# A change to a kernel

A Trainium2 kernel in raw Bass. Each change is traced through the code before it is run; then its result is given, and at the end why.

## The inputs

The reference program's inputs, by name, type and shape:

~~~text
L0_attn_x: float32 [8, 512, 128]
L0_attn_W_attn: float32 [128, 384]
L0_attn_W_proj: float32 [128, 128]
L0_ffn_router_w: float32 [128, 8]
L0_ffn_w1: float32 [8, 128, 512]
L0_ffn_w2: float32 [8, 512, 128]
L0_c: float32 [8, 128]
L0_wmod: float32 [128, 768]
L1_attn_w_in: float32 [128, 384]
L1_attn_w_gate: float32 [128, 256]
L1_attn_b_gate: float32 [256]
L1_attn_amplitudes: float32 [16, 21]
L1_attn_sharpness: float32 [16, 21]
L1_attn_offsets: float32 [16, 21]
L1_ffn_g1: float32 [128]
L1_ffn_Wq: float32 [128, 128]
L1_ffn_Wdkv: float32 [128, 64]
L1_ffn_Wuk: float32 [64, 128]
L1_ffn_Wuv: float32 [64, 128]
L1_ffn_Wo: float32 [128, 128]
L1_ffn_g2: float32 [128]
L1_ffn_gate_w: float32 [128, 8]
L1_ffn_w1: float32 [8, 128, 256]
L1_ffn_w2: float32 [8, 256, 128]
L1_c: float32 [8, 128]
L1_wmod: float32 [128, 768]
~~~

## The kernel

This version passes the check below. Parts that the changes do not touch are left out, as marked.

~~~python
import concourse.bass as bass
from concourse import mybir
from contextlib import ExitStack
from dataclasses import dataclass
FP32 = mybir.dt.float32
BF16 = mybir.dt.bfloat16
INT32 = mybir.dt.int32
ALU = mybir.AluOpType
ACT = mybir.ActivationFunctionType
AX = mybir.AxisListType
P = 128
B = 8
T = 512
TT = T // P
C = 128
H = 16
HD = C // H
G = H // 4
NL = 64
SEG = T // NL
PAIRS = H // 2
N_ITER = 6
E = 8
# ... lines 24 to 37 left out
        self.eng, self.sem, self.base, self.links, self.turn, self.n = eng, sem, base, links, turn, 0
    def link(self, ins, passed=None):
        self.n += 1
        ins.then_inc(self.sem, 1)
        if self.turn is None:
            self.eng.wait_ge(self.sem, self.base + self.n)
        elif passed is None:
            self.eng.wait_ge(self.sem, self.turn * self.links + (self.base + self.n))
        else:
            wait_apart(self.eng, self.sem, self.turn * self.links + (self.base + self.n), passed)
    def done(self):
        assert self.n == self.links, ("links", self.n, self.links)
def bc(ap, shape):
    return ap.to_broadcast(shape)
# ... lines 52 to 54 left out
def adaln_kernel(nc, L0_attn_x, L0_attn_W_attn, L0_attn_W_proj, L0_ffn_router_w, L0_ffn_w1, L0_ffn_w2,
# ... lines 56 to 59 left out
    bias_dram = nc.dram_tensor("bias_dram", (H, 2 * T), FP32, kind="Internal").ap()
    slots_in = nc.dram_tensor("slots_in", (E * CAP, C), FP32, kind="Internal").ap()
    slots_out = nc.dram_tensor("slots_out", (E * CAP, C), FP32, kind="Internal").ap()
# ... lines 63 to 65 left out
    mods_dram = nc.dram_tensor("mods_dram", (2 * 4, B, C), FP32, kind="Internal").ap()
# ... lines 67 to 80 left out
        gate_keep = sb("gate_keep", [P, B * TT])
# ... lines 82 to 98 left out
NV_BANK = 7
NT_BUFS = 6
# ... lines 101 to 119 left out
    for name, k, at in PRODUCTS:
# ... lines 121 to 124 left out
    return sorted(found, key=lambda what: what[0] not in TURNS)
def product_slots():
    slots, freed, count = {}, {}, {True: 0, False: 0}
    for m in range(FIRST_PHASE, END_PHASE):
        for what in products(m):
# ... lines 130 to 135 left out
    b, off = divmod(m - at, PHASES)
    return b if off == 0 and 0 <= b < B else None
def layer0_phase(nc, sb_, sem, ps, x_sb, ident, half, mod_col, mods_dram, bias_dram, gate_keep, slot_all, slots_in,
                 parts_dram, marks_dram, x, W_attn, W_proj, router_w, c0, wmod0, c1, wmod1, amplitudes, sharpness, offsets):
    local = ExitStack()
    with local:
# ... lines 142 to 158 left out
        mean_var = [sb(f"mean_var{n}", [P, TT, 2]) for n in range(2)]
        var_eps = [sb(f"var_eps{n}", [P, TT]) for n in range(2)]
        rstd = [sb(f"rstd{n}", [P, TT]) for n in range(2)]
        xn = sb("xn", [P, TT, C])
# ... lines 163 to 165 left out
        qk = sb("qk", [P, 2, T])
        parts = sb("parts", [P, 2, 3, T], BF16)
# ... lines 168 to 178 left out
        KT = sb("KT", [P, PAIRS, NL])
        AV_first = sb("AV_first", [P, PAIRS, 2, NL])
        AV = sb("AV", [P, 2, PAIRS, 2, NL])
        X = sb("X", [P, PAIRS, NL])
# ... lines 183 to 190 left out
        Z = sb("Z", [P, PAIRS, NL])
# ... lines 192 to 199 left out
        before = sb("before", [P, TT + 1, E])
        count = sb("count", [P, TT, E])
# ... lines 202 to 213 left out
        NT = sb("NT", [P, NT_BUFS, TT, P])
# ... lines 215 to 224 left out
        LT = sb("LT", [P, PAIRS, T])
# ... lines 226 to 259 left out
        var_ready = [sem("var_ready0"), sem("var_ready1")]
        rstd_ready = [sem("rstd_ready0"), sem("rstd_ready1")]
# ... lines 262 to 301 left out
        def x_tile(b, t):
            return x_sb[:, b * TT + t, :]
        def x_rows(b):
            return x_sb[:, b * TT:(b + 1) * TT, :]
# ... lines 306 to 425 left out
                def scaled(half_):
                    n = slice(4 * half_, 4 * half_ + 4)
                    pool.wait_ge(gauss_ready, half_ + 1)
                    nc.gpsimd.tensor_tensor(gauss[:, n], gauss[:, n], bc(amp[:].unsqueeze(1), [P, 4, H * KG]),
                                            ALU.mult).then_inc(gauss_scaled, 1)
# ... lines 431 to 748 left out
                def link(ins):
                    chain.n += 1
                    ins.then_inc(ny_order, 1)
                def linked():
                    if chain.n:
                        dve.wait_ge(ny_order, chain.n)
                def statistics(n, b):
                    if n == 0:
                        dve.wait_ge(x_loaded[b], 16)
                    for t in range(TT):
                        last = nc.vector.bn_stats(stats[n][:, t, :], x_tile(b, t))
                    link(last)
                def variance(n):
                    linked()
                    for t in range(TT):
                        last = nc.vector.bn_aggr(mean_var[n][:, t, :], stats[n][:, t, :])
                    link(last)
                    linked()
                    nc.vector.tensor_scalar_add(var_eps[n][:], mean_var[n][:, :, 1], LN_EPS).then_inc(var_ready[n], 1)
                def normalised(n, b, dst):
                    dve.wait_ge(rstd_ready[n], b + 1)
                    for t in range(TT):
                        last = nc.vector.tensor_scalar(dst[:, t, :], x_tile(b, t), mean_var[n][:, t, 0:1], rstd[n][:, t:t + 1],
                                                       ALU.subtract, ALU.mult)
                    return last
                def split(b, s, part):
                    if part == 0:
                        wait_freed(dve, NY_SLOT["q" if s == 0 else "k", b, 0])
                        if b:
                            dve.wait_ge(lm_parts_ready, b)
                        nc.vector.tensor_reduce(lm[:, s, :], qk[:, s, :].rearrange("p (l n) -> p l n", n=SEG), AX.X,
                                                ALU.add).then_inc(lm_summed[s], 1)
                    if part == 1:
                        if b:
                            dve.wait_ge(parts_stored[s], 16 * b)
                        link(nc.vector.tensor_copy(parts[:, s, 0, :], qk[:, s, :]))
                        linked()
                        link(nc.vector.tensor_tensor(qk[:, s, :], qk[:, s, :], parts[:, s, 0, :], ALU.subtract))
                    if part == 2:
                        linked()
                        nc.vector.tensor_copy(parts[:, s, 1, :], qk[:, s, :]).then_inc(last_part[s], 1)
# ... lines 790 to 1020 left out
def expert_programs(nc, sb_, sem, ps, ident, strips, bias_dram, slots_in, slots_out, experts_stored, strips_loaded, w1, w2):
# ... lines 1022 to 1067 left out
    def tensor(pe):
        def turn(e):
# ... lines 1070 to 1099 left out
    def vector(dve):
        def turned(e):
# ... lines 1102 to 1114 left out
TILES = H * TT
# ... lines 1116 to 1123 left out
PRE_OF = {b - 1: b for b in range(1, B)}
MID_OF = {b + 1: b for b in range(B)}
PARTS = [(0, 0), (0, 1)] + [p for b in range(2, B) for p in ((0, b), (1, b - 2))] + [(1, B - 2), (1, B - 1)]
PART_NO = {p: n for n, p in enumerate(PARTS)}
# ... lines 1128 to 1131 left out
GROUPS = ((0, 1), (2, 3), (4, 5))
DENSE = (B - 2, B - 1)
ROUTED = B - len(DENSE)
# ... lines 1135 to 1139 left out
def turned_step(a, c):
    return begin(a, c) + (T_LAG, B_LAG)[a] + more(a, c // TILES)
# ... lines 1142 to 1144 left out
    return begin(a, GROUP * k) + OUT_AT[a] + more(a, k // 4)
def divide_step(a, k):
    return out_step(a, k) + (5 if a == 0 else 4 if k // 4 > ROUTED - 2 else 7)
# ... lines 1148 to 1155 stand in the diff
DENSE_STAGES = dict(wo=1, add=3, square=4, power=5, scale=7, turn=10, logits=12, top0=15, top1=16, gap=18,
                    combine=20, first=18, each=6, second=2, tanh=1, mul=2, ye=9, half=2, sum=2)
LAST_STAGES = dict(wo=0, add=1, square=2, power=3, scale=4, turn=5, logits=7, top0=9, top1=9, gap=10,
                   combine=11, first=8, each=2, second=0, tanh=1, mul=1, ye=3, half=0, sum=2)
GROUP_OF = {b: g for g, batches in enumerate(GROUPS) for b in batches}
REGION = [T * len(batches) for batches in GROUPS]
REGION_BASE = [E * sum(REGION[:g]) for g in range(len(GROUPS))]
REGION_ROWS = E * sum(REGION)
PAIRS_OF = [(2 * T * len(batches) // P + E) // 2 for batches in GROUPS]
MOST = 2 * max(PAIRS_OF)
# ... lines 1166 to 1172 left out
    places, last = {}, {}
    for n, (_, at) in enumerate(BLOCK_PAIRS):
        slot = n % W_BUFS if n < WIDE_FROM else (n - WIDE_FROM + W_BUFS) % (2 * W_BUFS)
        past = last.setdefault(slot, [])
        before = past[-1] if past else None
# ... lines 1178 to 1181 left out
WEIGHTS = weight_places()
CLEAR_AT = (56, 130, 184, 248, 312)
TABLE_AT = TILES + 56
COMBINE = {0: (483, 2), 1: (507, 2), 2: (556, 2), 3: (594, 4), 4: (642, 1), 5: (660, 1)}
COMBINE_ADD, COMBINE_DONE = 9, 10
def combine_step(b, stage):
    first, every = COMBINE[b]
    return first + {"row": 0, "add": (2 * TT - 1) * every + COMBINE_ADD, "done": (2 * TT - 1) * every + COMBINE_DONE}[stage]
def routing(b):
# ... lines 1191 to 1196 stand in the diff
    p = dense(b)
    return p["first"] + p["each"] * e + p["second"] * f
# ... lines 1199 to 1205 left out
STEPS = MOE_START[B - 1] + dense_done(B - 1) + 1
# ... lines 1207 to 1224 left out
def scatter_at(m):
    found = []
    for b in range(ROUTED):
        part, off = divmod(m - MOE_START[b] - routing(b)["scatter"], SCATTER_EVERY[b])
# ... lines 1229 to 1231 left out
def gather_at(m):
    found = []
    for b, (first, every) in COMBINE.items():
        part, off = divmod(m - first, every)
# ... lines 1236 to 1250 left out
def stack_loads():
# ... lines 1252 to 1254 left out
    for m, a, k in sorted(steps):
# ... lines 1256 to 1258 left out
        past.append((a, k))
        if a == 1:
# ... lines 1261 to 1271 stand in the diff
VARIANCES = {what: n for n, (_, what) in enumerate(sorted(VARIANCE_AT))}
COMBINED = sorted(COMBINE, key=COMBINE.get)
X_DONE = [b for _, b in sorted([(combine_step(b, "add"), b) for b in COMBINE] + [
    (MOE_START[b] + dense_done(b), b) for b in DENSE])]
def keys(a, q):
    return T if a == 0 else (q + 1) * P
def turns():
    at = {m: [] for m in range(-1, STEPS)}
# ... lines 1280 to 1283 left out
    for k in range(4 * B):
        at[begin(1, GROUP * (k + 1)) + MX_AT + more(1, k // 4) // 2].append(("mx", k))
    for a in range(2):
        for k in range(4 * B):
            at[out_step(a, k) + 2].append(("O", (a, k)))
        for b in range(B):
            at[turn_step(a, b)].append(("turn", (a, b)))
    for s, b in MID_OF.items():
# ... lines 1292 to 1298 stand in the diff
        for stage, name in (("wo", "wo"), ("turn", "xf"), ("logits", "lg")) + ((("count", "ct"),) if b < ROUTED else ()):
            at[MOE_START[b] + p[stage]].append((name, b))
    for n, (_, first) in enumerate(BLOCK_PAIRS):
        at[first + PAIR_STAGES["turn"]].append(("bx", n))
        at[first + PAIR_STAGES["out"]].append(("by", n))
    return at
TURNS_AT = turns()
SLOT = {what: n for n, what in enumerate(what for m in range(-1, STEPS) for what in TURNS_AT[m])}
XN_TURNS = sorted((c, what) for what, c in SLOT.items() if what[0] in ("xp", "xm"))
XN_BEFORE = {what: before for (_, what), (before, _) in zip(XN_TURNS[1:], XN_TURNS)}
# ... lines 1309 to 1317 left out
        for what in [w for w in todo if w[0] == "T"] + hidden + [w for w in todo if w[0] != "T"]:
# ... lines 1319 to 1340 left out
    for what in OUTS:
# ... lines 1342 to 1345 left out
def layer1_phase(nc, sb_, sem, ps, x_sb, ident, half, mod_col, mods_dram, bias_dram, parts_dram, gate_keep,
                 slot_all, slots_in, slots_out, rows_dram, placed_dram, table_dram, ex_w1, ex_w2, w_in, w_gate, b_gate, g1, Wq, Wdkv, Wuk, Wuv, Wo, g2, gate_w, w1, w2, out):
    local = ExitStack()
    with local:
# ... lines 1350 to 1368 left out
        y0 = sb("y0", [P, TT, C])
        v_aug = [[sb(f"v_aug{a}{n}", [P, TT, H, VW]) for n in range(2)] for a in range(2)]
        gb0_now = sb("gb0_now", [P, C])
        mid_rows = sb("mid_rows", [P, 3, C])
# ... lines 1373 to 1383 left out
        experts = expert_programs(nc, sb_, sem, ps, ident, strips, bias_dram, slots_in, slots_out, experts_stored,
                                  strips_loaded, ex_w1, ex_w2)
        stats = [sb(f"l1_stats{n}", [P, TT, 6]) for n in range(2)]
        mean_var = [sb(f"l1_mean_var{n}", [P, TT, 2]) for n in range(2)]
        var_eps = [sb(f"l1_var_eps{n}", [P, TT]) for n in range(4)]
        rstd = [sb(f"l1_rstd{n}", [P, TT]) for n in range(4)]
        xn = sb("l1_xn", [P, TT, C])
# ... lines 1391 to 1411 left out
        qk = sb("l1_qk", [P, 2, T])
        parts = sb("l1_parts", [P, 2, 3, T], BF16)
# ... lines 1414 to 1427 left out
        xf = sb("l1_xf", [P, TT, C])
        y_tok = sb("y_tok", [P, 2, TT, C])
        gates = sb("gates", [P, B, 2, TT])
        chosen = sb("chosen", [P, len(GROUPS[0]), 2, TT, E])
        both = sb("both", [P, len(GROUPS[0]), TT, E], BF16)
# ... lines 1433 to 1448 left out
        plan = sb("plan", [P, 2, 2, MOST], INT32)
# ... lines 1450 to 1454 left out
        gathered = sem("gathered")
        var_ready = sem("l1_var_ready")
# ... lines 1457 to 1462 stand in the diff
        parts_stored = sem("l1_parts_stored")
        stacked = [sem(f"l1_stacked{n}") for n in range(STACK_BUFS)]
# ... lines 1465 to 1469 left out
        turned = sem("turned")
# ... lines 1471 to 1502 left out
        second_part = sem("l1_second_part")
# ... lines 1504 to 1508 left out
        def x_tile(b, t):
            return x_sb[:, b * TT + t, :]
        def x_rows(b):
            return x_sb[:, b * TT:(b + 1) * TT, :]
        def h_of(b):
            return h_tok[:, b % 3]
        def turned_keys(k):
            return (PT_even, PT_odd)[k % 2][:, :, 0:T - k * P]
        def wait_turned(eng, what):
            eng.wait_ge(turned, SLOT[what] + 1)
        def wait_moved(eng, what):
            eng.wait_ge(moved, SLOT[what] + 1)
        with nc.Block() as block:
            @block.sync
            def _(sp):
# ... lines 1524 to 1562 left out
                def stack_up(a, k):
# ... lines 1564 to 1569 left out
                    for r in range(2):
                        for n in range(3):
                            rows = [[H * T, HD], [0, 3] if r == 0 else [C * T, 3], [1, 4 * T]]
                            at = (2 * a + b % 2) * 6 * C * T + (3 * r + (n if r == 0 else 0)) * C * T + head_group(a, k) * 4 * T
# ... lines 1574 to 1608 left out
                def load_block_rows(n):
# ... lines 1610 to 1615 left out
                    for k in range(2):
                        at = planned_at(g, 0, 2 * i + k, REGION_ROWS // P - 1)
                        sp.dma_start(x_b[:, n % X_BUFS, k, :], rows_dram[bass.ds(at, 1)].rearrange("a p c -> p (a c)")).then_inc(x_loaded[n % X_BUFS], 16)
                def load_block_weights(n):
                    g, i = BLOCK_PAIRS[n][0], PAIR_IN_GROUP[n]
                    _, slot, count, before = WEIGHTS[n]
# ... lines 1622 to 1632 left out
                def store_x(b):
                    sp.wait_ge(x_done, X_DONE.index(b) + 1)
                    sp.dma_start(out[b].rearrange("(t p) c -> p t c", p=P), x_rows(b)).then_inc(stored, 16)
                def clear_rows(r):
                    if r >= REGION[0] // (4 * P):
                        sp.wait_ge(rows_cleared, 16 * r)
                    sp.dma_start(rows_dram[r * 32:(r + 1) * 32].rearrange("n (q a) c -> (n q) (a c)", a=2).rearrange("(p m) c -> p m c", p=P),
                                 bc(mask[:, 0:2 * C].unsqueeze(1), [P, 16, 2 * C])).then_inc(rows_cleared, 16)
                clear_rows(0)
                for m in range(STEPS):
                    s, i = divmod(m, TILES)
                    pre, mid = PRE_OF.get(s), MID_OF.get(s)
# ... lines 1645 to 1655 left out
                    for n, place in WEIGHTS.items():
                        if place[0] == m:
                            load_block_weights(n)
                    if pre is not None and i == 30:
                        store_parts(0, pre)
                    if mid is not None and i == 57:
                        store_parts(1, mid)
                    for (a, k), load in STACK_LOADS.items():
                        if load[0] == m:
# ... lines 1665 to 1671 stand in the diff
                    for b, k in router_at(m):
                        if k == router_steps(b):
                            moe_row(b + 1)
                    for b in combine_at(m, "row"):
# ... lines 1676 to 1685 left out
            def _(pool):
# ... lines 1687 to 1711 left out
                def gather(b, tiles):
                    if b:
                        pool.wait_ge(x_in, b)
# ... lines 1715 to 1720 left out
                def power(n, b):
                    pool.wait_ge(var_ready, VARIANCES[n, b] + 1)
                    nc.gpsimd.tensor_tensor(rstd[n][:], var_eps[n][:], bc(half[:], [P, TT]), ALU.pow).then_inc(rstd_ready, 1)
# ... lines 1724 to 1727 left out
                order = Chain(pool, pool_order)
                def split_max(k):
# ... lines 1730 to 1735 left out
                    nc.gpsimd.tensor_tensor(max_parts[:, k % 2, 2], nmax1[:, k % 2], max_parts[:, k % 2, 1],
                                            ALU.subtract).then_inc(max_split, 1)
                def scatter(b, part):
# ... lines 1739 to 1748 left out
                def gather_placed(b, part):
# ... lines 1750 to 1756 left out
                    k, t = divmod(part, TT)
                    nc.gpsimd.indirect_dma_start(y_tok[:, k, t, :], None, placed_dram[g],
                                                 bass.IndirectOffsetOnAxis(ap=placed_index[:, b, k, t:t + 1], axis=0),
                                                 bounds_check=2 * P * PAIRS_OF[g] - 1, oob_is_err=False).then_inc(y_gathered, 16)
                def gate_sum(b, half_):
# ... lines 1762 to 1769 stand in the diff
                for k in range(2):
# ... lines 1771 to 1776 stand in the diff
                    d, last = divmod(m - LATE, GROUP)
# ... lines 1778 to 1785 stand in the diff
                        power(1, mid)
                    if mid is not None and i == 42:
                        power(2, mid)
                    for half_ in range(2):
# ... lines 1790 to 1798 stand in the diff
                            power(3, b)
                    for b, part in scatter_at(m):
                        scatter(b, part)
                    for b, part in gather_at(m):
                        gather_placed(b, part)
                    for b, k in dense_at(m):
                        if k == dense(b)["power"]:
                            power(3, b)
            @block.scalar
            def _(act):
# ... lines 1809 to 1814 left out
                def move(a, c):
                    _, q, j = tile_of(c)
# ... lines 1817 to 1830 left out
                def evacuate(name, k):
# ... lines 1832 to 1843 left out
                    if name == "turn":
                        if k in TURN_BEFORE:
                            a, b = TURN_BEFORE[k]
                            wait_turned(act, ("gate1" if a == 0 else "wo", b))
                        nc.scalar.copy(oT[:], src).then_inc(moved, 1)
                    if name in ("gate0", "gate1"):
                        half_ = gated[:, 0:2, :] if name == "gate0" else gated[:, 2:4, :]
                        nc.scalar.copy(half_, src.rearrange("p (t c) -> p t c", t=2)).then_inc(moved, 1)
                    if name == "xm":
                        nc.scalar.activation(hT[:], src, ACT.Copy, scale=g1_col[:]).then_inc(moved, 1)
                    if name == "xp":
                        nc.scalar.activation(hT[:], src, ACT.Identity, bias=mod_col[:, 1, 0, k:k + 1],
                                             scale=mod_col[:, 1, 1, k:k + 1]).then_inc(moved, 1)
# ... lines 1857 to 1868 left out
                    if name == "ml":
                        at = TILES * (k + 1) + 48
# ... lines 1871 to 1891 left out
                    if name == "bx":
                        nc.scalar.activation(xT_b[:], src[:, 0:2 * P].rearrange("p (i s) -> p i s", i=2), ACT.Copy,
                                             scale=g2_col[:]).then_inc(moved, 1)
# ... lines 1895 to 1914 left out
                def block_exponent(n):
# ... lines 1916 to 1918 left out
                    nc.scalar.activation(hid_b[:].rearrange("p i f s -> p (i f s)"), ps[:, SIDE2, :], ACT.Tanh,
                                         scale=0.5).then_inc(block_tanh, 1)
                def moe(b, i):
# ... lines 1922 to 1929 left out
                    for e in range(E):
                        n = DENSE.index(b) * E + e
                        for f in range(FT1):
                            if i == hidden_at(b, e, f) + p["tanh"]:
# ... lines 1934 to 1936 left out
                                nc.scalar.activation(hid[:, e % 2, f, :], ps[:, hidden_bank(b, e, f), :], ACT.Tanh,
                                                     scale=0.5).then_inc(hid_tanh, 1)
                for m in range(STEPS):
                    s, i = divmod(m, TILES)
                    for what in TURNS_AT[m - 1]:
# ... lines 1942 to 1950 stand in the diff
                    if s in MID_OF and i == 22:
                        act.wait_ge(gated_ready, 2 * MID_OF[s] + 2)
                        nc.scalar.activation(gated[:, :, C:2 * C], gated[:, :, C:2 * C], ACT.Tanh, scale=0.5).then_inc(sigmoid_ready, 1)
                    for b, k in router_at(m):
                        if k == routing(b)["square"]:
# ... lines 1956 to 1961 stand in the diff
                        first_experts()
                    for b, k in dense_at(m):
                        moe(b, k)
            @block.tensor
            def _(pe):
                experts.tensor(pe)
                pe.wait_ge(l1_loaded, 16 * 11)
                pe.wait_ge(l1_pool, 18 + len(GROUPS))
                def scores(n):
                    a, c = ORDERED[n]
                    k, q, j = tile_of(c)
                    _, buffer, count, _ = STACK_LOADS[a, k]
                    h = 4 * buffer + j
                    if c % GROUP == 0:
                        pe.wait_ge(stacked[buffer], 96 * count)
# ... lines 1977 to 1989 left out
                def transpose(c):
# ... lines 1991 to 1994 left out
                    last.then_inc(turned, 1)
                def scores_turned(c):
# ... lines 1997 to 2004 left out
                    nc.tensor.matmul(ps[:, to, 0:P], ident_b[:], mask_turned[:], start=False, stop=True).then_inc(turned, 1)
                def values_begin(a, k):
# ... lines 2007 to 2011 left out
                    if k % 4 == 0:
                        wait_moved(pe, ("pv" if a == 0 else "mv", b))
# ... lines 2014 to 2034 left out
                def turn(name, k):
# ... lines 2036 to 2052 left out
                    if name in ("gate0", "gate1"):
                        if name == "gate0":
                            wait_moved(pe, ("turn", (0, k)))
                        for t in range(2):
                            u = t if name == "gate0" else 2 + t
# ... lines 2058 to 2064 stand in the diff
                        if name != "pk":
                            wait_moved(pe, ("xp" if name == "pq" else "xm", k))
                        w = {"pq": w_in_sb[:, 2 * C:3 * C], "pk": w_in_sb[:, 0:C], "mq": Wq_sb[:]}[name]
# ... lines 2068 to 2077 left out
                    if name == "wo":
                        wait_moved(pe, ("turn", (1, k)))
                        for t in range(TT):
                            last = nc.tensor.matmul(ps[:, to, t * C:(t + 1) * C], oT[:, t * P:(t + 1) * P], Wo_sb[:], start=True, stop=True)
                    if name == "lg":
                        wait_moved(pe, ("xf", k))
# ... lines 2084 to 2097 left out
                    last.then_inc(turned, 1)
# ... lines 2099 to 2180 left out
            def _(dve):
# ... lines 2182 to 2191 left out
                wide = [P, TT, C]
                few = [P, TT, E]
                chain = Chain(dve, dve_order)
                def link(ins):
                    chain.n += 1
                    ins.then_inc(dve_order, 1)
                def linked():
                    if chain.n:
                        dve.wait_ge(dve_order, chain.n)
                def row(src):
                    return bc(src.unsqueeze(1), wide)
                def wait_xn(what):
                    if what in XN_BEFORE:
                        dve.wait_ge(turned, XN_BEFORE[what] + 1)
                def shift(a, c):
# ... lines 2207 to 2209 left out
                    if a == 0:
                        hg = head_group(0, k)
                        if c % TILES in (2 * GROUP, 3 * GROUP):
                            dve.wait_ge(strips_next, 16 * (E + 2 * (c // TILES) + c % TILES // GROUP - 1))
# ... lines 2214 to 2226 left out
                def divide(a, k):
# ... lines 2228 to 2230 left out
                    if g == 0 and b:
                        wait_turned(dve, ("turn", (a, b - 1)))
# ... lines 2233 to 2238 left out
                def statistics(n, b):
                    for t in range(TT):
                        last = nc.vector.bn_stats(stats[n][:, t, :], x_tile(b, t))
                    link(last)
                def variance(n):
                    for t in range(TT):
                        last = nc.vector.bn_aggr(mean_var[n][:, t, :], stats[n][:, t, :])
                    link(last)
                    linked()
                    nc.vector.tensor_scalar_add(var_eps[n][:], mean_var[n][:, :, 1], LN_EPS).then_inc(var_ready, 1)
                def normalised(n, b):
                    dve.wait_ge(rstd_ready, VARIANCES[n, b] + 1)
                    for t in range(TT):
                        last = nc.vector.tensor_scalar(xn[:, t, :], x_tile(b, t), mean_var[n][:, t, 0:1], rstd[n][:, t:t + 1],
                                                       ALU.subtract, ALU.mult)
                    return last
                def root_input(n):
                    nc.vector.tensor_scalar(var_eps[n][:], ssum[n - 2][:], 1.0 / C, RMS_EPS, ALU.mult, ALU.add).then_inc(var_ready, 1)
                def mean_square(n, b):
                    for t in range(TT):
                        link(nc.vector.tensor_tensor_reduce(out=(xn if n == 2 else xf)[:, t, :], in0=h_of(b)[:, t, :], in1=h_of(b)[:, t, :],
                                                            scale=1.0, scalar=0.0, op0=ALU.mult, op1=ALU.add,
                                                            accum_out=ssum[n - 2][:, t:t + 1]))
                        linked()
# ... lines 2263 to 2299 stand in the diff
                        dve.wait_ge(sigmoid_ready, b + 1)
                        if 3 <= b:
                            dve.wait_ge(x_folded, min(b - 2, ROUTED))
                        link(nc.vector.scalar_tensor_tensor(out=h, in0=gated[:, :, C:2 * C], scalar=1.0, in1=gated[:, :, 0:C],
                                                            op0=ALU.add, op1=ALU.mult))
# ... lines 2305 to 2339 stand in the diff
                def squared(b):
                    dve.wait_ge(mla_read, b + 1)
# ... lines 2342 to 2344 left out
                def root_scaled(b):
                    dve.wait_ge(rstd_ready, VARIANCES[3, b] + 1)
# ... lines 2347 to 2353 stand in the diff
                    nc.vector.tensor_tensor(x_rows(b), x_rows(b), h, ALU.add).then_inc(x_folded, 1)
                def top(n, mine):
# ... lines 2356 to 2358 left out
                    link(nc.vector.tensor_tensor(small[:, n], logit[:], bc(tops[:, n].unsqueeze(2), few), ALU.is_equal))
                    linked()
                    link(nc.vector.tensor_tensor(small[:, n], small[:, n], bc(rank[:].unsqueeze(1), few), ALU.mult))
# ... lines 2362 to 2370 left out
                    else:
                        nc.vector.tensor_tensor(tops[:, 2], tops[:, 1], tops[:, 0], ALU.subtract).then_inc(gap_ready, 1)
                def tally(b):
# ... lines 2374 to 2378 left out
                    ins = nc.vector.tensor_tensor(both[:, i], chosen[:, i, 0], chosen[:, i, 1], ALU.add)
                    if b == GROUPS[g][-1]:
# ... lines 2381 to 2384 left out
                        ins = nc.vector.tensor_copy(counted[:], totals[:])
                    ins.then_inc(both_ready, 1)
                def place(b):
# ... lines 2388 to 2399 left out
                def gate_pair(b):
                    dve.wait_ge(gap_exp, 2 * b + 2 if b < ROUTED else ROUTED + b + 1)
# ... lines 2402 to 2406 left out
                def plan_blocks(g, step):
                    count = 2 * PAIRS_OF[g]
# ... lines 2409 to 2412 left out
                    square = wide_b.rearrange("p n e -> p (n e)")[:, 0:E * E].rearrange("p (e k) -> p e k", e=E)
# ... lines 2414 to 2465 left out
                def router(b, k):
                    p = routing(b)
                    g = GROUP_OF[b]
                    mine = chosen[:, GROUPS[g].index(b)]
                    if k == p["add"]:
                        latent_added(b)
                    if k == p["var"]:
                        dve.wait_ge(gap_exp, 2 * b + 1)
                        root_input(3)
                    if k == p["scale"]:
                        root_scaled(b)
                    if k == p["fold"]:
                        fold(b)
                    for n in range(2):
                        if k == p[f"top{n}"]:
                            if n == 0:
                                wait_moved(dve, ("lg", b))
                            top(n, mine[:, n])
                    if k == p["both"]:
                        tally(b)
                    if k == p["place"]:
# ... lines 2487 to 2496 left out
                def add_placed(b):
# ... lines 2498 to 2510 left out
                    nc.vector.tensor_tensor(x_rows(b), x_rows(b), y_tok[:, 0], ALU.add).then_inc(x_done, 1)
                def moe(b, i):
# ... lines 2513 to 2552 left out
                    if i == dense_done(b):
                        dve.wait_ge(ye_added, (DENSE.index(b) + 1) * E * HALVES)
                        dve.wait_ge(rows_loaded[2], 16 * (b + 1))
# ... lines 2556 to 2563 stand in the diff
                    for what in tiles_at(m):
                        shift(*what)
# ... lines 2566 to 2573 stand in the diff
                        nc.vector.tensor_scalar_mul(ps[:, SIDE, :], mask[:], 0.0).then_inc(l1_consts, 1)
                    for b, k in router_at(m):
                        router(b, k)
# ... lines 2577 to 2589 left out
def _by_width(w, first):
    import numpy as _np
    n = w.shape[0]
    turned = w[:, first:first + C].reshape(n, H, HD).transpose(0, 2, 1).reshape(n, C)
# ... lines 2594 to 2616 left out
~~~

## The check

Each version is built for the chip and then run in the instruction-level simulator with its race detector on. The run must end, and the outputs must be finite and agree with the reference within bounds. A version can fail by a data race, a semaphore race, a deadlock, NaN or inf, wrong values, a read of memory that it has not written, or a refusal by the build. The simulator fills memory that was never written with NaN and refuses most reads of bytes that still belong to an earlier tile. The race detector takes semaphore waits and drains, with what follows from them, as order. Queue order serves between TensorE's matmuls and transposes, except in the row-tile case below; on another engine it does not order a compute instruction's write after an earlier compute instruction's read, whatever the distance. It also counts as data races, when nothing orders them, two engines on one PSUM bank and 32-partition quadrant, reads included; two matmuls from different row tiles of one tiling mode into one bank and quadrant; and two Pool instructions in which different Q7 cores both read or both write the same 16 partitions, the cores being counted from each operand's start partition. A wait on an engine's compute instruction covers its earlier compute instructions. Most reads of SBUF or PSUM bytes last written under another tensor's name are refused, padding included.

## Change 1, to the kernel above

~~~diff
--- before.py
+++ after.py
@@ -1148,8 +1148,8 @@
 def turn_step(a, b):
     return divide_step(a, 4 * b + 3) + (1 if a == 1 and b > ROUTED - 2 else 2)
 MOE_START = {b: turn_step(1, b) + 1 for b in range(B)}
-MIXED_STAGES = dict(wo=1, add=3, square=5, var=8, power=9, scale=15, turn=17, logits=19, top0=21, top1=25, both=25, gap=27, count=28,
-                    place=37, gates=37, scatter=38, plan=(50, 52, 54, 56, 58), fold=41)
+MIXED_STAGES = dict(wo=1, add=4, square=6, var=9, power=10, scale=13, turn=17, logits=19, top0=21, top1=25, both=25, gap=27, count=28,
+                    place=37, gates=37, scatter=38, plan=(45, 49, 53, 55, 57), fold=41)
 LATE_STAGES = dict(wo=2, add=5, square=7, var=9, power=10, scale=11, turn=14, logits=17, top0=20, top1=22, both=24, gap=25, count=27,
                    place=30, gates=30, scatter=31, plan=(32, 33, 34, 35, 36), fold=38)
 SCATTER_EVERY = {0: 2, 1: 2, 2: 2, 3: 2, 4: 4, 5: 1}
@@ -1191,6 +1191,10 @@
     return MIXED_STAGES if b < ROUTED - 2 else LATE_STAGES
 def router_steps(b):
     return max(routing(b)["fold"], routing(b)["plan"][-1]) + 1
+def pre_step(b, stage):
+    if b == 1:
+        return {"y0": 3, "y1": 5, "x": 7, "statistics": 9, "var": 11, "power": 12, "xn": 13, "split": 24}[stage]
+    return TILES * (b - 1) + {"y0": -7, "y1": -3, "x": 0, "statistics": 5, "var": 9, "power": 10, "xn": 13, "split": 24}[stage]
 def dense(b):
     return DENSE_STAGES if b < B - 1 else LAST_STAGES
 def hidden_at(b, e, f):
@@ -1261,11 +1265,12 @@
             maxima[k] = sum(x == 1 for x, _ in past)
     return found, maxima
 STACK_LOADS, MAXIMA = stack_loads()
-MADE_AT = [(-1, ("xp", 0))] + [(TILES * s + 11, ("xp", b)) for s, b in PRE_OF.items()] + [
-    (TILES * s + 43, ("xm", b)) for s, b in MID_OF.items()] + [(MOE_START[b] + routing(b)["scale"], ("xf", b)) for b in range(ROUTED)] + [
+MADE_AT = [(-1, ("xp", 0))] + [(pre_step(b, "xn"), ("xp", b)) for b in range(1, B)] + [
     (MOE_START[b] + dense(b)["scale"], ("xf", b)) for b in DENSE]
 TOKENS_MADE = {what: n for n, (_, what) in enumerate(sorted(MADE_AT))}
-VARIANCE_AT = [(-1, (0, 0))] + [(TILES * s + 9, (0, b)) for s, b in PRE_OF.items()] + [
+ROOTS_AT = [(TILES * s + 43, ("xm", b)) for s, b in MID_OF.items()] + [(MOE_START[b] + routing(b)["scale"], ("xf", b)) for b in range(ROUTED)]
+TOKENS_SCALED = {what: n for n, (_, what) in enumerate(sorted(ROOTS_AT))}
+VARIANCE_AT = [(-1, (0, 0))] + [(pre_step(b, "var"), (0, b)) for b in range(1, B)] + [
     (TILES * s + at, (n, b)) for s, b in MID_OF.items() for at, n in ((31, 1), (41, 2))] + [
     (MOE_START[b] + routing(b)["var"], (3, b)) for b in range(ROUTED)] + [
     (MOE_START[b] + dense(b)["square"], (3, b)) for b in DENSE]
@@ -1292,7 +1297,7 @@
         for off, name in ((17, "gate0"), (18, "gate1"), (45, "xm"), (47, "mq"), (48, "ml"), (50, "mk"), (51, "mv")):
             at[TILES * s + off].append((name, b))
     for s, b in PRE_OF.items():
-        for off, name in ((14, "xp"), (20, "pq"), (22, "pk"), (23, "pv")):
+        for off, name in ((15, "xp"), (20, "pq"), (22, "pk"), (23, "pv")):
             at[TILES * s + off].append((name, b))
     for b in range(B):
         p = routing(b) if b < ROUTED else dense(b)
@@ -1457,6 +1462,7 @@
         rstd_ready = sem("l1_rstd_ready")
         x_in = sem("l1_x_in")
         tok_ready = sem("l1_tok_ready")
+        tok_scaled, y_scaled, mid_sum, x_mid = experts.passed
         rows_loaded = [sem(f"rows_loaded{n}") for n in range(3)]
         mid_rows_used = sem("mid_rows_used")
         parts_ready = sem("l1_parts_ready")
@@ -1665,7 +1671,7 @@
                             stack_up(a, k)
                     if s < B and i in (GROUP + 1, 2 * GROUP + 1):
                         next_strips(s, i // GROUP + 1)
-                    if pre is not None and pre < B - 1 and i == 60:
+                    if pre is not None and pre < B - 1 and i == 20:
                         pre_row(pre + 1)
                     if mid is not None and mid < B - 1 and i == 61:
                         mid_row(mid + 1)
@@ -1762,8 +1768,16 @@
                     wait_moved(pool, (f"gate{half_}", b))
                     rows = gated[:, 2 * half_:2 * half_ + 2, :]
                     nc.gpsimd.tensor_tensor(rows, rows, bc(b_gate_sb[:].unsqueeze(1), [P, 2, 2 * C]), ALU.add).then_inc(gated_ready, 1)
+                def x_added(b):
+                    pool.wait_ge(y_scaled, E + b)
+                    nc.gpsimd.tensor_tensor(x_rows(b), x_rows(b), y0[:], ALU.add).then_inc(x_in, 1)
+                def x_gated(b):
+                    pool.wait_ge(mid_sum, E + b + 1)
+                    nc.gpsimd.tensor_tensor(x_rows(b), x_rows(b), h_of(b), ALU.add).then_inc(x_mid, 1)
                 def last_part(k, a, b):
                     pool.wait_ge(second_part, 2 * PART_NO[a, b] + k + 1)
+                    if PART_NO[a, b]:
+                        order.link(nc.gpsimd.tensor_tensor(qk[:, k, :], qk[:, k, :], parts[:, k, 0, :], ALU.subtract))
                     nc.gpsimd.tensor_tensor(parts[:, k, 2, :], qk[:, k, :], parts[:, k, 1, :], ALU.subtract).then_inc(parts_ready, 1)
                 gather(0, range(TT))
                 power(0, 0)
@@ -1771,6 +1785,9 @@
                     last_part(k, 0, 0)
                 gather(1, range(TT))
                 for m in range(STEPS):
+                    for b in range(1, B):
+                        if m == pre_step(b, "x"):
+                            x_added(b)
                     s, i = divmod(m, TILES)
                     if 0 <= m - 1 < BIAS:
                         shift(m - 1)
@@ -1778,8 +1795,10 @@
                     if last == 0 and 1 <= d <= 4 * B:
                         split_max(d - 1)
                     pre, mid = PRE_OF.get(s), MID_OF.get(s)
-                    if pre is not None and i == 10:
+                    if pre is not None and m == pre_step(pre, "power"):
                         power(0, pre)
+                    if mid is not None and i == 27:
+                        x_gated(mid)
                     if pre is not None and pre < B - 1 and i - GATHER_AT in range(0, 4 * TT, 4):
                         gather(pre + 1, [(i - GATHER_AT) // 4])
                     if mid is not None and i == 32:
@@ -1790,9 +1809,9 @@
                         if mid is not None and i == 19 + half_:
                             gate_sum(mid, half_)
                     for k in range(2):
-                        if pre is not None and i == 25 + 4 * k:
+                        if pre is not None and i == 26 + 3 * k:
                             last_part(k, 0, pre)
-                        if mid is not None and i == 52 + 4 * k:
+                        if mid is not None and i == 51 + 4 * k:
                             last_part(k, 1, mid)
                     for b, k in router_at(m):
                         if k == routing(b)["power"]:
@@ -1942,9 +1961,17 @@
                         evacuate(*what)
                     for what in outs_at(m):
                         o_out(*what)
+                    if s in MID_OF and i == 43:
+                        b = MID_OF[s]
+                        act.wait_ge(rstd_ready, VARIANCES[2, b] + 1)
+                        for t in range(TT):
+                            last = nc.scalar.activation(xn[:, t, :], h_of(b)[:, t, :], ACT.Copy, scale=rstd[2][:, t:t + 1])
+                        last.then_inc(tok_scaled, 1)
                     if s in MID_OF and i == 39:
                         b = MID_OF[s]
                         act.wait_ge(mid_rows_used, b + 1)
+                        if ("xm", b) in XN_BEFORE:
+                            act.wait_ge(turned, XN_BEFORE["xm", b] + 1)
                         for t in range(TT):
                             last = nc.scalar.activation(xn[:, t, :], h_of(b)[:, t, :], ACT.Square, accum_out=ssum[0][:, t:t + 1])
                         last.then_inc(mid_squares, 1)
@@ -1956,6 +1983,11 @@
                             squares(b)
                         if k == routing(b)["gap"]:
                             gap_exponent(b)
+                        if k == routing(b)["scale"]:
+                            act.wait_ge(rstd_ready, VARIANCES[3, b] + 1)
+                            for t in range(TT):
+                                last = nc.scalar.activation(xf[:, t, :], h_of(b)[:, t, :], ACT.Copy, scale=rstd[3][:, t:t + 1])
+                            last.then_inc(tok_scaled, 1)
                     for n in pairs_at(m, "tanh"):
                         block_exponent(n)
                     if m == BIAS + 20:
@@ -2058,7 +2090,10 @@
                             last = nc.tensor.matmul(ps[:, to, t * 2 * C:(t + 1) * 2 * C], oT[:, u * P:(u + 1) * P],
                                                     w_gate_sb[:], start=True, stop=True)
                     if name in ("xp", "xm", "xf"):
-                        pe.wait_ge(tok_ready, TOKENS_MADE[name, k] + 1)
+                        if (name, k) in TOKENS_SCALED:
+                            pe.wait_ge(tok_scaled, E + TOKENS_SCALED[name, k] + 1)
+                        else:
+                            pe.wait_ge(tok_ready, TOKENS_MADE[name, k] + 1)
                         for t in range(TT):
                             last = nc.tensor.transpose(ps[:, to, t * P:(t + 1) * P], (xf if name == "xf" else xn)[:, t, :], ident[:])
                     if name in ("pq", "pk", "mq"):
@@ -2263,37 +2298,53 @@
                     root_input(n)
                 def split(k, a, b, part):
                     if part == 0:
-                        s = PART_NO[a, b]
                         wait_moved(dve, (("pq", "pk", "mq", "mk")[2 * a + k], b))
-                        link(nc.vector.tensor_tensor(qk[:, k, :], qk[:, k, :], parts[:, k, 0, :], ALU.subtract))
+                        if PART_NO[a, b]:
+                            nc.vector.tensor_tensor(parts[:, k, 1, :], qk[:, k, :], parts[:, k, 0, :], ALU.subtract).then_inc(second_part, 1)
+                        else:
+                            link(nc.vector.tensor_tensor(qk[:, k, :], qk[:, k, :], parts[:, k, 0, :], ALU.subtract))
                     if part == 1:
                         linked()
                         nc.vector.tensor_copy(parts[:, k, 1, :], qk[:, k, :]).then_inc(second_part, 1)
-                def pre(b, i):
-                    if i == 3:
+                def scaled(b, half_):
+                    if half_ == 0:
                         dve.wait_ge(gathered, 16 * TT * (b + 1))
                         dve.wait_ge(rows_loaded[0], 16 * (b + 1))
-                        for t in range(TT):
-                            last = nc.vector.scalar_tensor_tensor(out=y0[:, t, :], in0=y0[:, t, :],
-                                                                  scalar=gate_keep[:, b * TT + t:b * TT + t + 1],
-                                                                  in1=gb0_now[:], op0=ALU.mult, op1=ALU.mult)
-                        link(last)
-                    if i == 7:
-                        linked()
-                        ins = nc.vector.tensor_tensor(x_rows(b), x_rows(b), y0[:], ALU.add)
-                        ins.then_inc(x_in, 1)
-                    if i == 9:
+                    for t in (2 * half_, 2 * half_ + 1):
+                        last = nc.vector.scalar_tensor_tensor(out=y0[:, t, :], in0=y0[:, t, :],
+                                                              scalar=gate_keep[:, b * TT + t:b * TT + t + 1],
+                                                              in1=gb0_now[:], op0=ALU.mult, op1=ALU.mult)
+                    return last
+                def first_pre():
+                    scaled(0, 0)
+                    link(scaled(0, 1))
+                    linked()
+                    nc.vector.tensor_tensor(x_rows(0), x_rows(0), y0[:], ALU.add).then_inc(x_in, 1)
+                    dve.wait_ge(x_in, 1)
+                    statistics(0, 0)
+                    linked()
+                    variance(0)
+                    normalised(0, 0).then_inc(tok_ready, 1)
+                    for k in range(2):
+                        for part in range(2):
+                            split(k, 0, 0, part)
+                def pre(b, m):
+                    if m == pre_step(b, "y0"):
+                        scaled(b, 0)
+                    if m == pre_step(b, "y1"):
+                        scaled(b, 1).then_inc(y_scaled, 1)
+                    if m == pre_step(b, "statistics"):
                         dve.wait_ge(x_in, b + 1)
                         statistics(0, b)
-                    if i == 9:
+                    if m == pre_step(b, "var"):
                         linked()
                         variance(0)
-                    if i == 11:
+                    if m == pre_step(b, "xn"):
                         wait_xn(("xp", b))
                         normalised(0, b).then_inc(tok_ready, 1)
-                    for at, k, part in ((22, 0, 0), (24, 0, 1), (26, 1, 0), (28, 1, 1)):
-                        if i == at:
-                            split(k, 0, b, part)
+                    for k in range(2):
+                        if m == pre_step(b, "split") + 3 * k:
+                            split(k, 0, b, 0)
                 def mid(b, i):
                     h = h_of(b)
                     if i == 23:
@@ -2305,35 +2356,33 @@
                     if i == 25:
                         linked()
                         dve.wait_ge(rows_loaded[1], 48 * (b + 1))
-                        link(nc.vector.scalar_tensor_tensor(out=h, in0=h, scalar=0.5, in1=row(mid_rows[:, 0]),
-                                                            op0=ALU.mult, op1=ALU.mult))
-                    if i == 27:
-                        linked()
-                        link(nc.vector.tensor_tensor(x_rows(b), x_rows(b), h, ALU.add))
+                        nc.vector.scalar_tensor_tensor(out=h, in0=h, scalar=0.5, in1=row(mid_rows[:, 0]),
+                                                       op0=ALU.mult, op1=ALU.mult).then_inc(mid_sum, 1)
                     if i == 29:
-                        linked()
+                        dve.wait_ge(x_mid, E + b + 1)
                         statistics(1, b)
                     if i == 31:
                         linked()
                         variance(1)
                     if i == 33:
-                        wait_xn(("xm", b))
-                        link(normalised(1, b))
-                    if i == 35:
-                        linked()
-                        link(nc.vector.tensor_tensor(h, xn[:], row(mid_rows[:, 2]), ALU.mult))
+                        dve.wait_ge(var_ready, VARIANCES[1, b] + 1)
+                        for t in range(TT):
+                            last = nc.vector.scalar_tensor_tensor(out=h[:, t, :], in0=x_tile(b, t), scalar=mean_var[1][:, t, 0:1],
+                                                                  in1=mid_rows[:, 2], op0=ALU.subtract, op1=ALU.mult)
+                        link(last)
                     if i == 37:
                         linked()
-                        nc.vector.tensor_tensor(h, h, row(mid_rows[:, 1]), ALU.add).then_inc(mid_rows_used, 1)
+                        dve.wait_ge(rstd_ready, VARIANCES[1, b] + 1)
+                        for t in range(TT):
+                            last = nc.vector.scalar_tensor_tensor(out=h[:, t, :], in0=h[:, t, :], scalar=rstd[1][:, t:t + 1],
+                                                                  in1=mid_rows[:, 1], op0=ALU.mult, op1=ALU.add)
+                        last.then_inc(mid_rows_used, 1)
                     if i == 41:
                         dve.wait_ge(mid_squares, b + 1)
                         root_input(2)
-                    if i == 43:
-                        dve.wait_ge(rstd_ready, VARIANCES[2, b] + 1)
-                        nc.vector.tensor_tensor(xn[:], h, bc(rstd[2][:].unsqueeze(2), wide), ALU.mult).then_inc(tok_ready, 1)
-                    for at, k, part in ((49, 0, 0), (51, 0, 1), (53, 1, 0), (55, 1, 1)):
-                        if i == at:
-                            split(k, 1, b, part)
+                    for k in range(2):
+                        if i == 49 + 4 * k:
+                            split(k, 1, b, 0)
                 def latent_added(b):
                     wait_moved(dve, ("wo", b))
                     nc.vector.tensor_tensor(h_of(b), h_of(b), xf[:], ALU.add).then_inc(mla_read, 1)
@@ -2347,7 +2396,7 @@
                     nc.vector.tensor_tensor(xf[:], h_of(b), bc(rstd[3][:].unsqueeze(2), wide), ALU.mult).then_inc(tok_ready, 1)
                 def fold(b):
                     h = h_of(b)
-                    dve.wait_ge(tok_ready, TOKENS_MADE["xf", b] + 1)
+                    dve.wait_ge(tok_scaled, E + TOKENS_SCALED["xf", b] + 1)
                     dve.wait_ge(rows_loaded[2], 16 * (b + 1))
                     link(nc.vector.tensor_tensor(h, h, row(gb_now[:]), ALU.mult))
                     linked()
@@ -2556,8 +2605,7 @@
                         link(nc.vector.tensor_tensor(h, h, row(gb_now[:]), ALU.mult))
                         linked()
                         nc.vector.tensor_tensor(x_rows(b), x_rows(b), h, ALU.add).then_inc(x_done, 1)
-                for i in range(30):
-                    pre(0, i)
+                first_pre()
                 dve.wait_ge(strips_loaded, 16 * STRIP_HEADS)
                 for m in range(STEPS):
                     s, i = divmod(m, TILES)
@@ -2566,8 +2614,8 @@
                     for what in OUTS:
                         if divide_step(*what) == m:
                             divide(*what)
-                    if s in PRE_OF:
-                        pre(PRE_OF[s], i)
+                    for b in range(1, B):
+                        pre(b, m)
                     if s in MID_OF:
                         mid(MID_OF[s], i)
                     if m == ZERO_AT:
~~~

### Trace

1. The hunks, in order.
 - Stages: `MIXED_STAGES` moves add 3→4, square 5→6, var 8→9, power 9→10, scale 15→13, and the plan steps.
 - `pre_step(b, stage)` is new.
 - `MADE_AT` loses all `xm` entries and the routed `xf` entries. These go to `ROOTS_AT`/`TOKENS_SCALED`.
 - The `xp` turn moves 14→15.
 - `tok_scaled, y_scaled, mid_sum, x_mid = experts.passed` is new.
 - SP: `pre_row` moves i 60→20.
 - Pool gains `x_added`, `x_gated` and a subtract in `last_part`, with new step times.
 - ACT gains an `xn` scaling at i == 43, a `turned` wait at i == 39, and an `xf` scaling at `routing(b)["scale"]`.
 - PE waits on `tok_scaled` for names in `TOKENS_SCALED`.
 - DVE: `split`, `scaled`, `first_pre`, `pre` and `mid` are rewritten. `fold` waits on `tok_scaled`. The loop calls `pre(b, m)`.

2. Does `y0` stay ordered now that Pool adds it? DVE issues `scaled(b, 0)` and `scaled(b, 1).then_inc(y_scaled, 1)`. Pool waits `y_scaled` at E + b: E+1 for b = 1, E+4 for b = 4, E+7 for b = 7. There is one increment per b from 1, so the counts match from a base of E. That base is set in left-out expert lines. `x_in` is raised once by DVE in `first_pre` and then by Pool. Pool's first rise needs a `y_scaled` that DVE issues after its own `dve.wait_ge(x_in, 1)`. `gather(b)` waits `x_in` at b, so `y0` is refilled only after the add has read it. This closes on those waits.

3. Does moving `pre_row(pre + 1)` to i == 20 overwrite `gb0_now` under a reader? For pre = 1 the load is for batch 2, while batch 1's reads are at steps 3 and 5. The next reads are at 64 − 7 = 57 and 61. The guarding wait in `pre_row` is left out, and the printed lines show no fault.

4. Do `x_rows(b)` and `h` stay ordered in `mid`? DVE writes h at i = 25 with `mid_sum`. Pool waits E + b + 1, adds into `x_rows(b)`, and raises `x_mid`. DVE waits `x_mid` at E + b + 1 before `statistics(1, b)` at 29, and so before overwriting h at 33. At 33 it waits its own `var_ready`, which covers `bn_aggr`, then `link(last)`. At 37 it does `linked()` and waits `rstd_ready`. `mid_rows_used` sits on the last reader of the rows. All ordered.

5. Can `split` race? For `PART_NO` above 0, DVE writes `parts[:, k, 1, :]` from `qk` minus `parts[:, k, 0, :]` and raises `second_part`. Pool waits 2·PART_NO + k + 1, rewrites `qk` through `order.link`, which waits for itself, and then forms part 2. Counts: (0,0) gives 1 and 2; (0,1) gives 3 and 4; the last, (1,7), is number 15 and gives 31 and 32. One increment per split agrees. Ordered.

6. Is `xn` safe between PE, ACT and DVE? At i == 39 ACT waits `turned` past the previous `xn` transpose, then squares into `xn`. At 43 it waits `rstd_ready` for (2, b), which follows `mid_squares`, `root_input(2)` and `power(2, b)`. The scaling is therefore ordered after the squares, and PE reads after `tok_scaled`. The DVE line `tensor_tensor(xn[:], h, ...)` with its `tok_ready` increment is deleted in this hunk. For `xm` the hand-over is complete.

7. Is the hand-over for `xf` equally complete? ACT's new lines at `k == routing(b)["scale"]` are `act.wait_ge(rstd_ready, VARIANCES[3, b] + 1)`, four activations into `xf[:, t, :]`, and `last.then_inc(tok_scaled, 1)`. The old DVE writer is `root_scaled(b)`: the same wait, then `nc.vector.tensor_tensor(xf[:], h_of(b), bc(rstd[3][:].unsqueeze(2), wide), ALU.mult).then_inc(tok_ready, 1)`. That line appears in the `fold` hunk as unchanged context. Dense batches may need the definition. The question is whether `router` still calls it.

8. `router(b, k)` is printed with `if k == p["scale"]: root_scaled(b)`. It lies between the hunk at old 2347 (new 2396) and the hunk at old 2556 (new 2605). Both have offset 49, so nothing between them changed. The DVE loop still runs `for b, k in router_at(m): router(b, k)`. For b = 0, at `MOE_START[0] + 13`, DVE therefore writes all of `xf`, and ACT writes all of `xf` at the same step.

9. Does anything order the two? Both engines wait for the same value, `rstd_ready` ≥ VARIANCES[3, 0] + 1, raised by Pool's `power(3, 0)`. ACT has no wait on `tok_ready` there. DVE has no wait on `tok_scaled` before its write; that wait is only in `fold`, at stage 41. The overview page of the Trainium skill states that engines run in parallel and synchronise only through semaphores. The two writes to the same 128-partition `xf` bytes are thus unordered on every schedule. The nearly equal values do not order them.

10. For `xf` of a routed batch PE's turn now waits `tok_scaled` in place of `tok_ready`.

11. A second effect is on the `tok_ready` count. `TOKENS_MADE` now counts `xp` and dense `xf` only, while each `root_scaled` of a routed batch still adds one. After `xf` of batch 0, the next `xp` wait is reached one increment early. This comes after the `xf` collision.

12. Remaining places. The `var_ready` and `rstd_ready` order holds: every var stage is one step ahead of its power stage (9/10 pre, 11/12 for b = 1, 31/32, 41/42, 9/10 routed), and ties resolve with n = 0 first on both engines. `first_pre` raises `tok_ready` to 1 for `xp` 0, as `MADE_AT` has it. No new operand looks illegal: Pool touches only SBUF, and scale operands are `[P, 1]` slices.

13. Weighing. The certain fault is the double writer of `xf` at the scale stage of routed batch 0, reached before any shifted `tok_ready` wait. No earlier deadlock or build refusal follows from the printed lines; the expert semaphores' base E is the main unseen point. The forecast is a data race on `xf` between DVE and ACT.

Verdict before the run: it fails with a data race (chance of passing: 4 in 100).

### Result

The version failed with a data race.

~~~text
RaceCondition: Single-core race (core 0)
WRITE(l1_xf) without proper synchronization with prior op WRITE(l1_xf) which is Activation instruction #991, but this WRITE is only synchronized with Activation instructions through #986.
Prior Instruction I-15262 : ACT Activation wait:S[l1_rstd_ready]>=12 out=[dt.float32@l1_xf_set:[[512, 128], [1, 128]]] in=[dt.float32@h_tok_set:[[1536, 128], [1, 128]], 0, dt.float32@l1_rstd3_set:[[4, 128], [1, 1]], 0] func=ActivationFunctionType.Copy 
Current Instruction I-31202 : DVE TensorTensor wait:S[l1_rstd_ready]>=12 out=[dt.float32@l1_xf_set:[[512, 128], [1, 512]]] in=[dt.float32@h_tok_set:[[1536, 128], [1, 512]], dt.float32@l1_rstd3_set:[[4, 128], [1, 4], [0, 128]]] op=AluOpType.mult  update:S[l1_tok_ready]++1
~~~

## Trying a fix

Steps 8 and 9 found this: the message's DVE `TensorTensor` into `l1_xf` is `root_scaled(0)`, its prior write ACT's #991, both waiting `l1_rstd_ready` >= 12. The routed call in `router` must go, which also ends the surplus `tok_ready` counts of step 11; dense batches keep the function.

~~~diff
--- before.py
+++ after.py
@@ -2522,6 +2522,4 @@
                         dve.wait_ge(gap_exp, 2 * b + 1)
                         root_input(3)
-                    if k == p["scale"]:
-                        root_scaled(b)
                     if k == p["fold"]:
                         fold(b)
~~~

With the call gone, ACT alone scales `xf` for routed batches, and PE and `fold` both wait on `tok_scaled`. `tok_ready` then rises once per `xp` and once per dense `xf`, as `TOKENS_MADE` counts. The remaining risks are a tie between `xm` and `xf` in `TOKENS_SCALED`, and later stages with left-out guards, such as the moved plan steps, which the first race may have hidden. A pass is likely. Chance of passing: 87 in 100.

The patched version passed the check.

The run confirms that the routed call of `root_scaled` was the fault and that the hand-over through `tok_scaled` holds without it; the patched version was not run on a chip. The patch cures: the second write and its increment are gone, and no wait was added. It gives up nothing of the change, which had moved this scaling to ACT. No tie between `xm` and `xf` or fault at a moved plan step showed. That dense batches still call `root_scaled`, and so raise `tok_ready` once per dense `xf`, rests on left-out lines of DVE's `moe`; the passing run agrees with it.

## Why change 1 failed

The rule, from the check and the Trainium skill's overview page: engines are ordered only by semaphores, and a wait that two engines share orders neither against the other. Before the change `root_scaled` alone wrote the scaled `xf`, and PE and `fold` waited for its `tok_ready`. Both writers form the same product, so the pair may leave nearly equal values.

The trace in hindsight. The forecast was right. Steps 7 to 9 decided it, with the unchanged `router` call proved by equal offsets, 2396 − 2347 = 2605 − 2556 = 49. The message names the pair of writes only; the early `tok_ready` count of step 11 is not in it. The patched version does not have the early count, because routed batches no longer call `root_scaled`. The base E in steps 2 and 13 rested on left-out expert lines; the patched version counts from the same base and passed.

To carry over. When a change moves a buffer's production to another engine, find the old producer's call sites as well as its definition. Confirm that the cases that moved no longer reach it, or that a wait orders the two writes, and that every count its semaphore increment feeds still agrees.
